# A change to a kernel

A Trainium2 kernel in raw Bass. Each change is traced through the code before it is run; then its result is given, and at the end why.

## The inputs

From the reference program:

~~~python
kernel_name = 'mk_adaln_d1_jaxref_r2_8bb737'
~~~

The reference program's inputs, by name, type and shape:

~~~text
L0_attn_x: float32 [8, 1024, 512]
L0_attn_time_decay: float32 [512]
L0_attn_time_first: float32 [512]
L0_attn_time_mix_key: float32 [1, 1, 512]
L0_attn_time_mix_value: float32 [1, 1, 512]
L0_attn_time_mix_receptance: float32 [1, 1, 512]
L0_attn_Wk: float32 [512, 512]
L0_attn_Wv: float32 [512, 512]
L0_attn_Wr: float32 [512, 512]
L0_attn_Wo: float32 [512, 512]
L0_attn_bo: float32 [512]
L0_ffn_w_gate: float32 [1408, 512]
L0_ffn_w_up: float32 [1408, 512]
L0_ffn_w_down: float32 [512, 1408]
L0_c: float32 [8, 512]
L0_wmod: float32 [512, 3072]
~~~

## The kernel

This version passes the check below. Parts that the changes do not touch are left out, as marked.

~~~python
import numpy as np
import concourse.bass as bass
from concourse import mybir
from contextlib import ExitStack
B, S, H, I = 8, 1024, 512, 1408
P = 128
BLOCK = 16
TILES = B * S // P
SEQ = S // P
KC = H // P
IC = I // P
CH = 2 * P
HALF = I // 2
NB, NBH = H // BLOCK, HALF // BLOCK
PIECE = HALF // 2
MODS = 6
EPS = 1e-5
SX, SW = 16.0, 256.0
SQ = 32.0
# ... lines 20 to 22 left out
CS_ROOT = float(np.float32(np.sqrt(0.19 * 2 ** 22)))
FIRST, LOOPED = 2, 7
def rwkv_swiglu_kernel(nc, x, time_decay, time_first, share_k, share_v, share_r, wk, wv, wr, wo, bo,
# ... lines 26 to 34 left out
    with ctx:
        def sb(name, shape, dt):
            return ctx.enter_context(nc.sbuf_tensor(name, shape, dt))
        def sem(name):
            return ctx.enter_context(nc.semaphore(name))
        w_gu = sb("w_gu", [P, KC, 2, 2, I], F16)
        w_dn = sb("w_dn", [P, 2, IC, H], F16)
        w_pr = sb("w_pr", [P, 4, 2, KC, H], F16)
        tab = sb("tab", [P, 4, H], F32)
        a_mod = sb("a_mod", [P, 2, KC, B], F32)
# ... lines 45 to 47 left out
        id32 = sb("id32", [P, P], F32)
        id16 = sb("id16", [P, P], F16)
        ones = sb("ones", [P, P], F16)
        bo3 = sb("bo3", [P, H], F16)
        mhalf = sb("mhalf", [P, 1], F32)
        zcol = sb("zcol", [P, KC], F32)
        xa = sb("xa", [P, 2, H], F32)
        st1 = sb("st1", [P, 16], F32)
        hT = sb("hT", [P, 2, KC, P + 1], F32)
        diff = sb("diff", [P, KC, P], F32)
        kin32 = sb("kin32", [P, 2, KC, P], F32)
        kin = sb("kin", [P, 2, 3, 2, KC, CH], F16)
# ... lines 60 to 64 left out
        carry = sb("carry", [P, 2, KC], F32)
        rw = sb("rw", [P, 2, 2, KC, CH], F16)
        x2 = sb("x2", [P, 4, H], F32)
        st2 = sb("st2", [P, 16], F32)
        hx = sb("hx", [P, H], F32)
        hxl = sb("hxl", [P, 2, H], F16)
        xT = sb("xT", [P, 2, KC, P], F16)
        tq = sb("tq", [P, HALF], F32)
        sq = sb("sq", [P, HALF], BF16)
        nq = sb("nq", [P, HALF], F16)
        sg = sb("sg", [P, 2, PIECE], F32)
        h2 = sb("h2", [P, 2, HALF], F32)
        h2l = sb("h2l", [P, 2, 2, HALF], F16)
        h2T = sb("h2T", [P, 2 * IC, P], F16)
        amax = sb("amax", [P, 3, NBH], F32)
        inv = sb("inv", [P, 3, NBH], F32)
        sneg = sb("sneg", [P, 3, NBH], F32)
        shi = sb("shi", [P, 3, NBH], BF16)
        slo = sb("slo", [P, 3, NBH], F16)
        bank = [ctx.enter_context(nc.psum_tensor(f"bank{i}", [P, 512], F32)) for i in range(8)]
        bank16 = [b[:, :].bitcast(F16) for b in bank]
        ps_k, ps_v, ps_r, ps_o, ps_t = bank[4], bank[5], bank[0], bank[6], bank[7]
# ... lines 87 to 95 left out
        wg_s, wg_v, wg_p, wg_t = (sem(n) for n in ("wg_s", "wg_v", "wg_p", "wg_t"))
        wg_c = sem("wg_c")
        wd_in, wd_s, wd_v, wd_p, wd_t = (sem(n) for n in ("wd_in", "wd_s", "wd_v", "wd_p", "wd_t"))
        wd_c = sem("wd_c")
# ... lines 100 to 104 left out
        ln1_v, ln1_p, ln1_s, ln1_t = (sem(n) for n in ("ln1_v", "ln1_p", "ln1_s", "ln1_t"))
        hT_s = sem("hT_s")
        mix_v = sem("mix_v")
        kinh_s, kinl_p = sem("kinh_s"), sem("kinl_p")
        kvr_t = sem("kvr_t")
        exp_s = sem("exp_s")
        cin_p, cout_p = sem("cin_p"), sem("cout_p")
        wkv_v = sem("wkv_v")
        rwh_s, rwl_p = sem("rwh_s"), sem("rwl_p")
        o_t, o_v, o_p, o_s = sem("o_t"), sem("o_v"), sem("o_p"), sem("o_s")
        aff_p = sem("aff_p")
        xq_v, xq_s, xq_p = sem("xq_v"), sem("xq_s"), sem("xq_p")
        xt_t, xt_s = sem("xt_t"), sem("xt_s")
        gu_t, sg_s = sem("gu_t"), sem("sg_s")
        h2_v = sem("h2_v")
        hq_v, hq_s, hq_p = sem("hq_v"), sem("hq_s"), sem("hq_p")
        ht_t, ht_s = sem("ht_t"), sem("ht_s")
        dn_t, fin_v = sem("dn_t"), sem("fin_v")
# ... lines 123 to 126 left out
        def apart(eng):
            eng.wait_ge(const_p, 1)
        def reach(eng, s, value):
# ... lines 130 to 132 left out
            if not isinstance(value, int) or value > 0:
                eng.wait_ge(s, value)
        def wait(eng, s, turn, k=None):
            t, j = turn
            per = PER[s]
            reach(eng, s, t * (SEQ * per) + (j * per + (per if k is None else k)))
        def wait_dma(eng, sems, turn):
            t, j = turn
            reach(eng, sems[j % len(sems)], t * (SEQ // len(sems) * 16) + (j // len(sems) + 1) * 16)
        def count(s, turn, k):
            return turn[0] * (SEQ * PER[s]) + (turn[1] * PER[s] + k)
        def at_seq(seq):
            return slice(seq, seq + 1) if isinstance(seq, int) else bass.ds(seq, 1)
        def tile_of(tiles, turn):
            return tiles[rows_of(turn), :]
        def rows_of(turn):
            t, j = turn
            return slice(j * P, (j + 1) * P) if isinstance(t, int) else bass.ds(t * (SEQ * P) + j * P, P)
        def mod_of(seq):
            return mod_dram[at_seq(seq)]
# ... lines 153 to 162 stand in the diff
            t, j = turn
            return not isinstance(t, int) or 0 <= j < TILES
        def later(turn, n):
            return turn[0], turn[1] + n
        def each_step(eng, step):
            for j in range(-6, FIRST):
                step((0, j))
            with eng.Fori(0, LOOPED) as t:
                for j in range(FIRST, FIRST + SEQ):
                    step((t, j))
            for j in range(FIRST + LOOPED * SEQ, TILES + 1):
                step((0, j))
        def scale_steps(eng, src, nb, slot, s, done):
            by_block = src.rearrange("p (j b) -> p b j", b=nb)
            cols = src.rearrange("p (j b) -> p j b", b=nb)
            a, r = amax[:, slot, 0:nb], inv[:, slot, 0:nb]
            nc.vector.tensor_reduce(a, by_block, AX.X, ALU.max, apply_absolute_value=True).then_inc(s, 1)
            reach(eng, s, done(1))
            nc.vector.tensor_scalar(r, a, TIE / 6.0, TINY, ALU.mult, ALU.max).then_inc(s, 1)
            reach(eng, s, done(2))
            nc.vector.reciprocal(r, r).then_inc(s, 1)
            reach(eng, s, done(3))
            nc.vector.tensor_tensor(cols, cols, r.unsqueeze(1).to_broadcast([P, BLOCK, nb]), ALU.mult).then_inc(s, 1)
        def round_steps(eng, src, nb, slot, hi, lo, s, done, scales_ready):
            n = nb * BLOCK
            nc.vector.scalar_tensor_tensor(tq[:, 0:n], sq[:, 0:n], C0, src, ALU.add, ALU.add).then_inc(s, 1)
            reach(eng, s, done(5))
            nc.vector.scalar_tensor_tensor(nq[:, 0:n], sq[:, 0:n], C0, tq[:, 0:n], ALU.add, ALU.subtract).then_inc(s, 1)
            reach(eng, s, done(6))
            scales_ready()
            q = nq[:, 0:n].rearrange("p (j b) -> p j b", b=nb)
            for part, scale in ((hi, shi), (lo, slo)):
                nc.vector.tensor_tensor(part.rearrange("p (j b) -> p j b", b=nb), q,
                                        scale[:, slot, 0:nb].unsqueeze(1).to_broadcast([P, BLOCK, nb]),
                                        ALU.mult).then_inc(s, 1)
        def square(src, n):
            return nc.scalar.activation(sq[:, 0:n], src, ACT.Square, scale=CS_ROOT)
        def scale_parts(eng, nb, slot, factor, s, done):
            n_, h_, l_ = sneg[:, slot, 0:nb], shi[:, slot, 0:nb], slo[:, slot, 0:nb]
            nc.gpsimd.tensor_scalar(n_, amax[:, slot, 0:nb], -factor / 6.0, -factor * TINY, ALU.mult, ALU.min).then_inc(s, 1)
            reach(eng, s, done(1))
            nc.gpsimd.tensor_copy(h_, n_).then_inc(s, 1)
            reach(eng, s, done(2))
            nc.gpsimd.tensor_tensor(l_, n_, h_, ALU.subtract).then_inc(s, 1)
        def norm_stats(eng, src, st, s, done, first):
            nc.vector.bn_stats(st[:, 0:6], src).then_inc(s, 1)
            value = done(first + 1)
            if not isinstance(value, int):
                value = eng.to_reg(value)
                apart(eng)
# ... lines 213 to 233 left out
        with nc.Block() as block:
# ... lines 235 to 285 left out
            def _(act):
                act.wait_ge(small_in, 16 * SMALL)
                nc.scalar.activation(cT, cT, ACT.Silu).then_inc(silu_s, 1)
# ... lines 289 to 291 left out
                nc.scalar.activation(decay[:, :], decay[:, :], ACT.Exp, scale=-1.0).then_inc(silu_s, 1)
                with act.Fori(0, KC) as r:
                    for m in range(4):
                        act.wait_ge(pr_t, r * 4 + (m + 1))
                        nc.scalar.activation(w_pr[:, m, 0, :, bass.ds(r * P, P)],
                                             bank[m][:, :].rearrange("p (k n) -> p k n", k=KC), ACT.Copy, scale=SW
                                             ).then_inc(pr_s, 1)
                with act.Fori(0, IC) as r:
                    for m in range(2):
                        act.wait_ge(wg_in[m], r * 16 + 16)
                        nc.scalar.copy(h2[:, m, 0:H].rearrange("p (j b) -> p j b", b=NB),
                                       xa[:, m, :].rearrange("p (b j) -> p j b", b=NB)).then_inc(wg_s, 1)
                        act.wait_ge(wg_v, r * 16 + (8 * m + 4))
                        square(h2[:, m, 0:H], H).then_inc(wg_s, 1)
                        act.wait_ge(wg_t, r * 2 + (m + 1))
                        for half in range(2):
                            nc.scalar.copy(gu_cols(m, half, r), gu_psum(m, half)).then_inc(wg_c, 1)
                with act.Fori(0, KC) as r:
                    act.wait_ge(wd_in, r * 16 + 16)
                    for m in range(2):
                        nc.scalar.copy(h2[:, m, :].rearrange("p (j b) -> p j b", b=NBH),
                                       stage[:, 0:I].rearrange("p (b m j) -> p m j b", b=NBH, m=2)[:, m]).then_inc(wd_s, 1)
                    for m in range(2):
                        act.wait_ge(wd_v, r * 16 + (8 * m + 4))
# ... lines 316 to 324 stand in the diff
                def link(ins):
                    k[0] += 1
                    ins.then_inc(mod_v, 1)
                    dve.wait_ge(mod_v, k[0])
                dve.wait_ge(const_p, 8)
                dve.wait_ge(small_in, 16 * SMALL)
                link(nc.vector.tensor_scalar(hx[:, :], hx[:, :], SQ * SW / 2.0 ** 6, None, ALU.mult))
                link(nc.vector.tensor_copy(hxl[:, 0, :], hx[:, :]))
                link(nc.vector.tensor_tensor(hx[:, :], hx[:, :], hxl[:, 0, :], ALU.subtract))
# ... lines 334 to 339 left out
                for m, to in enumerate((0, 1, 2, 4, 3, 5)):
                    row, src = modrow[:, to, :], bank[m][0:B, :]
                    if m in (3, 4):
                        row, src = row.rearrange("q (j b) -> q j b", b=NB), src.rearrange("q (b j) -> q j b", b=NB)
# ... lines 344 to 354 left out
                with dve.Fori(0, KC) as r:
                    for m in range(4):
                        dve.wait_ge(pr_s, r * 4 + (m + 1))
                        nc.vector.scalar_tensor_tensor(
                            w_pr[:, m, 1, :, bass.ds(r * P, P)], bank[m][:, :].rearrange("p (k n) -> p k n", k=KC), SW,
                            w_pr[:, m, 0, :, bass.ds(r * P, P)], ALU.mult, ALU.subtract).then_inc(pr_v, 1)
                with dve.Fori(0, IC) as r:
                    for m in range(2):
                        done = lambda n: r * 16 + (8 * m + n)
                        dve.wait_ge(wg_s, r * 4 + (2 * m + 1))
                        scale_steps(dve, h2[:, m, 0:H], NB, m, wg_v, done)
                        dve.wait_ge(wg_s, r * 4 + (2 * m + 2))
                        round_steps(dve, h2[:, m, 0:H], NB, m, h2l[:, 0, m, 0:H], h2l[:, 1, m, 0:H], wg_v, done,
                                    lambda: dve.wait_ge(wg_p, r * 6 + (3 * m + 3)))
                with dve.Fori(0, KC) as r:
                    for m in range(2):
                        done = lambda n: r * 16 + (8 * m + n)
                        dve.wait_ge(wd_s, r * 4 + (m + 1))
                        scale_steps(dve, h2[:, m, :], NBH, m, wd_v, done)
                        dve.wait_ge(wd_s, r * 4 + (m + 3))
                        round_steps(dve, h2[:, m, :], NBH, m, h2l[:, 0, m, :], h2l[:, 1, m, :], wd_v, done,
                                    lambda: dve.wait_ge(wd_p, r * 6 + (3 * m + 3)))
            @block.tensor
            def _(pe):
                pe.wait_ge(silu_s, 1)
                for m in range(MODS):
                    pe.wait_ge(wmod_in[m % 2], 16 * (m // 2 + 1))
                    for k in range(KC):
                        last = nc.tensor.matmul(bank[m][0:B, :], cT[:, k, :], wmod_tile[m % 2][:, k, :],
                                                start=(k == 0), stop=(k == KC - 1))
                    last.then_inc(mod_t, 1)
                pe.wait_ge(const_p, 8)
                pe.wait_ge(mod_v, ROWS_DONE)
                for n, m in enumerate((1, 0)):
                    for k in range(KC):
                        at = (n * KC + k) * B
                        last = nc.tensor.transpose(bank[7][:, at:at + B], modrow[:, m, k * P:(k + 1) * P], id32[0:B, 0:B])
                last.then_inc(mod_t, 1)
                with pe.Fori(0, KC) as r:
                    for m in range(4):
                        pe.wait_ge(pr_in[m], r * 16 + 16)
                        for k in range(KC):
                            last = nc.tensor.transpose(bank[m][:, k * P:(k + 1) * P], x2[:, m, k * P:(k + 1) * P], id32[:, :])
                        last.then_inc(pr_t, 1)
                with pe.Fori(0, IC) as r:
                    for m in range(2):
                        pe.wait_ge(wg_v, r * 16 + (8 * m + 8))
                        for k in range(KC):
                            for a in range(2):
                                at = (2 * k + a) * P
                                last = nc.tensor.transpose(bank16[4 + m][:, at:at + P], h2l[:, a, m, k * P:(k + 1) * P], id16[:, :])
                        last.then_inc(wg_t, 1)
                pe.wait_ge(pr_v, 16)
                with pe.Fori(0, KC) as r:
                    pe.wait_ge(wd_v, r * 16 + 16)
                    transpose_h2(wd_t)
        with nc.Block() as block:
            @block.sync
            def _(sp):
                def step(g):
# ... lines 415 to 427 left out
                    if runs(g) and j % SEQ == 0:
                        wait(sp, fin_v, o, 1)
                        sp.dma_start(tab[:, 3, :], mod_of(t + j // SEQ)[:, 3, :].to_broadcast([P, H])).then_inc(gb_in, 16)
                    if runs(o):
                        wait(sp, fin_v, o)
# ... lines 433 to 437 left out
            def _(pool):
                def step(g):
                    t, j = g
                    p = later(g, 2)
                    if runs(p):
                        cp, oc = (p[1] // 2) % 2, 2 * (p[1] % 2)
                        wait(pool, rwh_s, p)
                        nc.gpsimd.tensor_tensor(rw[:, cp, 1, oc:oc + 2, :], th[:, :, :], rw[:, cp, 0, oc:oc + 2, :],
                                                ALU.subtract).then_inc(rwl_p, 1)
                    p = later(g, 3)
                    if runs(p):
# ... lines 449 to 451 left out
                        for n, s in enumerate((num, den)):
                            if p[1] % SEQ < 2:
                                nc.gpsimd.memset(s[:, :, 0:1], 0.0).then_inc(cin_p, 1)
                            else:
                                nc.gpsimd.tensor_copy(s[:, :, 0:1], carry[:, n, oc:oc + 2].unsqueeze(2)).then_inc(cin_p, 1)
                    n = later(g, 5)
                    if runs(n):
                        wait(pool, ln1_v, n)
                        wait(pool, ln1_s, later(n, -1))
                        norm_factors(pool, st1, ln1_p, lambda k: count(ln1_p, n, k))
                    n = later(g, 4)
                    if runs(n):
                        cp, at = (n[1] // 2) % 2, (n[1] % 2) * P
                        for m in range(3):
                            wait(pool, kinh_s, n, m + 1)
# ... lines 467 to 475 stand in the diff
                        wait(pool, o_s, later(n, -1))
                        norm_factors(pool, st2, o_p, lambda k: count(o_p, n, k))
                        wait(pool, o_s, n)
                        reach(pool, tab_in, (t + (n[1] // SEQ + 1)) * 16)
# ... lines 480 to 485 stand in the diff
                    if runs(p):
                        oc = 2 * (p[1] % 2)
                        wait(pool, wkv_v, p, 5)
                        for n, s in enumerate((num, den)):
                            nc.gpsimd.tensor_copy(carry[:, n, oc:oc + 2].unsqueeze(2), s[:, :, CH:CH + 1]).then_inc(cout_p, 1)
# ... lines 491 to 536 stand in the diff
                        wait(act, kvr_t, p, 1)
                        nc.scalar.activation(ek[:, :, :], both(ps_k), ACT.Exp, scale=1.0 / (SX * SW)).then_inc(exp_s, 1)
                        wait(act, rwl_p, later(p, -1))
                        wait(act, kvr_t, p, 3)
                        nc.scalar.activation(th[:, :, :], both(ps_r), ACT.Tanh, scale=0.5 / (SX * SW)).then_inc(exp_s, 1)
# ... lines 542 to 561 stand in the diff
                            wait(act, ht_t, g, i + 1)
# ... lines 563 to 568 stand in the diff
                def step(g):
                    t, j = g
                    o = later(g, -1)
                    if runs(o):
                        wait(dve, dn_t, o)
                        reach(dve, gb_in, (t + (o[1] // SEQ + 1)) * 16)
                        nc.vector.scalar_tensor_tensor(tq[:, 0:H], ps_o[:, :], 1.0 / (SQ * SW), tab[:, 3, :],
                                                       ALU.mult, ALU.mult).then_inc(fin_v, 1)
                    n1, n4, n = later(g, 5), later(g, 4), later(g, 1)
                    p = later(g, 3)
                    if runs(n1):
                        wait_dma(dve, xa_in, n1)
                        wait(dve, ln1_p, later(n1, -1))
                        norm_stats(dve, xa[:, n1[1] % 2, :], st1, ln1_v, lambda k: count(ln1_v, n1, k), 0)
                    if runs(o):
                        wait(dve, fin_v, o, 1)
                        nc.vector.tensor_tensor(x2[:, o[1] % 4, :], tq[:, 0:H], x2[:, o[1] % 4, :], ALU.add).then_inc(fin_v, 1)
                    if runs(n4):
# ... lines 587 to 604 stand in the diff
                        reach(dve, tab_in, (t + (n[1] // SEQ + 1)) * 16)
                        nc.vector.scalar_tensor_tensor(tq[:, 0:H], ps_o[:, :], 1.0 / (SQ * SW), tab[:, 0, :],
                                                       ALU.mult, ALU.mult).then_inc(o_v, 1)
                        wait(dve, o_v, n, 1)
                        nc.vector.tensor_tensor(x2[:, n[1] % 4, :], tq[:, 0:H], x2[:, n[1] % 4, :], ALU.add).then_inc(o_v, 1)
                        wait(dve, o_v, n, 2)
# ... lines 611 to 631 stand in the diff
                    wait(dve, sg_s, g, i + 1)
                    nc.vector.scalar_tensor_tensor(h2[:, half, at:at + PIECE], bank[2 * (i % 2) + 1][:, 0:PIECE],
                                                   1.0 / (SQ * SW), sg[:, i % 2, :], ALU.mult, ALU.mult).then_inc(h2_v, 1)
                def mix(n):
                    q = n[1] % 2
                    now, before = hT[:, q, :, 1:P + 1], hT[:, q, :, 0:P]
                    wait(dve, hT_s, n)
                    nc.vector.tensor_tensor(diff[:, :, :], now, before, ALU.subtract).then_inc(mix_v, 1)
                    wait(dve, mix_v, n, 1)
                    for m in range(3):
                        at = (n[0], 3 * n[1] + m - 2)
# ... lines 643 to 645 left out
                        for k in range(KC):
                            nc.vector.scalar_tensor_tensor(kin32[:, (n[1] + m) % 2, k, :], diff[:, k, :], mixw[:, m, k:k + 1],
                                                           before[:, k, :], ALU.mult, ALU.add).then_inc(mix_v, 1)
                def wkv_scans(p):
                    oc = 2 * (p[1] % 2)
                    wait(dve, cin_p, p)
                    wait(dve, exp_s, p, 1)
                    wait(dve, kvr_t, p, 2)
# ... lines 654 to 660 left out
                def wkv_quotient(p):
                    oc = 2 * (p[1] % 2)
                    for n, (s, e) in enumerate(((num, ekv), (den, ek))):
                        for u in range(2):
                            wait(dve, wkv_v, p, 2 + 2 * n + u)
                            nc.vector.scalar_tensor_tensor(e[:, u, :], e[:, u, :], bonus[:, oc + u:oc + u + 1], s[:, u, 0:CH],
                                                           ALU.mult, ALU.add).then_inc(wkv_v, 1)
                    wait(dve, wkv_v, p, 9)
                    nc.vector.reciprocal(ek[:, :, :], ek[:, :, :]).then_inc(wkv_v, 1)
                    wait(dve, exp_s, p, 2)
                    nc.vector.scalar_tensor_tensor(th[:, :, :], th[:, :, :], 1.0, ekv[:, :, :], ALU.add, ALU.mult
                                                   ).then_inc(wkv_v, 1)
                    wait(dve, wkv_v, p, 11)
                    nc.vector.tensor_tensor(th[:, :, :], th[:, :, :], ek[:, :, :], ALU.mult).then_inc(wkv_v, 1)
                each_step(dve, step)
            @block.tensor
            def _(pe):
                def products(out, left, right):
                    n = len(left)
                    for k in range(n):
                        for i, (a, b) in enumerate(((0, 0), (0, 1), (1, 0))):
# ... lines 682 to 725 stand in the diff
                        tile = (t, 2 * (p[1] // 2) + 1)
                        wait(pe, kinh_s, tile)
                        wait(pe, kinl_p, tile)
                        wait(pe, exp_s, later(p, -1))
                        wait(pe, wkv_v, later(p, -1), 1)
                        for m, dst in enumerate((ps_k, ps_v, ps_r)):
                            if m == 2 and runs(g):
                                wait(pe, sg_s, g, 3)
                            for u in range(2):
                                ch = (oc + u) * P
                                last = products(dst[:, u * CH:(u + 1) * CH],
# ... lines 737 to 761 stand in the diff
        'L0_ffn_w_gate', 'L0_ffn_w_up', 'L0_ffn_w_down', 'L0_c', 'L0_wmod']
_OUTS = [((B, S, H), 'float32')]
def kernel(**inputs):
    import numpy as _np
    import concourse.bacc as _bacc
# ... lines 767 to 782 left out
~~~

## The check

Each version is built for the chip and then run in the instruction-level simulator with its race detector on. The run must end, and the outputs must be finite and agree with the reference within bounds. A version can fail by a data race, a semaphore race, a deadlock, NaN or inf, wrong values, a read of memory that it has not written, or a refusal by the build. The simulator fills memory that was never written with NaN and refuses most reads of bytes that still belong to an earlier tile.

## Change 1, to the kernel above

~~~diff
--- before.py
+++ after.py
@@ -153,10 +153,10 @@
         def both(ps):
             return ps[:, :].rearrange("p (u n) -> p u n", u=2)
         def transpose_h2(s):
-            rows = h2l[:, :, :, :].rearrange("p a h n -> p (a h n)")
+            rows = h2l[:, :, :, :].rearrange("p a h n -> p a (h n)")
             for n in range(2 * IC):
-                at = (n % 8) * P
-                last = nc.tensor.transpose(bank16[1 + n // 8][:, at:at + P], rows[:, n * P:(n + 1) * P], id16[:, :])
+                at, k, a = (n % 8) * P, n // 2, n % 2
+                last = nc.tensor.transpose(bank16[1 + n // 8][:, at:at + P], rows[:, a, k * P:(k + 1) * P], id16[:, :])
                 if n % 8 == 7 or n == 2 * IC - 1:
                     last.then_inc(s, 1)
         def runs(turn):
@@ -316,9 +316,10 @@
                         square(h2[:, m, :], HALF).then_inc(wd_s, 1)
                     for n in range(3):
                         act.wait_ge(wd_t, r * 3 + (n + 1))
-                        a, z = 8 * n, min(8 * n + 8, 2 * IC)
-                        nc.scalar.copy(w_dn[:, :, :, bass.ds(r * P, P)].rearrange("p a i n -> p (a i) n")[:, a:z, :],
-                                       bank16[1 + n][:, 0:(z - a) * P].rearrange("p (t n) -> p t n", n=P)).then_inc(wd_c, 1)
+                        a, z = 4 * n, min(4 * n + 4, IC)
+                        nc.scalar.copy(w_dn[:, :, a:z, bass.ds(r * P, P)].rearrange("p a i n -> p i a n"),
+                                       bank16[1 + n][:, 0:2 * (z - a) * P].rearrange("p (i a n) -> p i a n", a=2, n=P)
+                                       ).then_inc(wd_c, 1)
             @block.vector
             def _(dve):
                 k = [0]
@@ -467,9 +468,8 @@
                             nc.gpsimd.tensor_tensor(kin[:, cp, m, 1, :, at:at + P], kin32[:, (n[1] + m) % 2],
                                                     kin[:, cp, m, 0, :, at:at + P], ALU.subtract).then_inc(kinl_p, 1)
                     if runs(g):
-                        for m in range(2):
-                            wait(pool, hq_v, g, 8 * m + 1)
-                            scale_parts(pool, NBH, m, SQ, hq_p, lambda k: count(hq_p, g, 3 * m + k))
+                        wait(pool, hq_v, g, 1)
+                        scale_parts(pool, NBH, 0, SQ, hq_p, lambda k: count(hq_p, g, k))
                     n = later(g, 1)
                     if runs(n):
                         wait(pool, o_v, n)
@@ -480,6 +480,10 @@
                         nc.gpsimd.tensor_tensor(hx[:, :], hx[:, :], tab[:, 1, :], ALU.mult).then_inc(aff_p, 1)
                         wait(pool, aff_p, n, 1)
                         nc.gpsimd.tensor_tensor(hx[:, :], hx[:, :], tab[:, 2, :], ALU.add).then_inc(aff_p, 1)
+                    if runs(g):
+                        wait(pool, hq_v, g, 9)
+                        scale_parts(pool, NBH, 1, SQ, hq_p, lambda k: count(hq_p, g, 3 + k))
+                    if runs(n):
                         wait(pool, xq_v, n, 1)
                         scale_parts(pool, NB, 2, SQ, xq_p, lambda k: count(xq_p, n, k))
                     p = later(g, 3)
@@ -491,46 +495,50 @@
                 each_step(pool, step)
             @block.scalar
             def _(act):
+                def high_inputs(n):
+                    cp, at = (n[1] // 2) % 2, (n[1] % 2) * P
+                    wait(act, kvr_t, (n[0], 2 * (n[1] // 2) - 3))
+                    for m in range(3):
+                        wait(act, mix_v, n, 1 + 4 * (m + 1))
+                        nc.scalar.copy(kin[:, cp, m, 0, :, at:at + P], kin32[:, (n[1] + m) % 2]).then_inc(kinh_s, 1)
+                def silu(g, i):
+                    wait(act, gu_t, g, i + 1)
+                    if i >= 2:
+                        wait(act, h2_v, g, i - 1)
+                    nc.scalar.activation(sg[:, i % 2, :], bank[2 * (i % 2)][:, 0:PIECE], ACT.Silu,
+                                         scale=1.0 / (SQ * SW)).then_inc(sg_s, 1)
+                def square_half(g, m):
+                    wait(act, hq_v, g, 8 * m + 4)
+                    square(h2[:, m, :], HALF).then_inc(hq_s, 1)
                 def step(g):
                     t, j = g
-                    if runs(g):
-                        wait(act, xt_t, g)
-                        nc.scalar.copy(xT[:, :, :, :].rearrange("p a k n -> p (a k n)"), bank16[7][:, :]).then_inc(xt_s, 1)
-                    p = later(g, 2)
+                    n, p = later(g, 1), later(g, 2)
                     if runs(p):
                         cp, oc = (p[1] // 2) % 2, 2 * (p[1] % 2)
                         wait(act, o_t, (t, 2 * (p[1] // 2) - 3))
                         wait(act, wkv_v, p)
                         nc.scalar.copy(rw[:, cp, 0, oc:oc + 2, :], th[:, :, :]).then_inc(rwh_s, 1)
-                    n = later(g, 4)
-                    if runs(n):
-                        cp, at = (n[1] // 2) % 2, (n[1] % 2) * P
-                        wait(act, kvr_t, (t, 2 * (n[1] // 2) - 3))
-                        for m in range(3):
-                            wait(act, mix_v, n, 1 + 4 * (m + 1))
-                            nc.scalar.copy(kin[:, cp, m, 0, :, at:at + P], kin32[:, (n[1] + m) % 2]).then_inc(kinh_s, 1)
-                    n = later(g, 5)
-                    if runs(n):
-                        wait(act, ln1_p, n)
-                        nc.scalar.activation(xa[:, n[1] % 2, :], xa[:, n[1] % 2, :], ACT.Identity, scale=st1[:, 9:10],
+                    if runs(g):
+                        silu(g, 0)
+                        silu(g, 1)
+                    if runs(later(g, 4)):
+                        high_inputs(later(g, 4))
+                    q = later(g, 5)
+                    if runs(q):
+                        wait(act, ln1_p, q)
+                        nc.scalar.activation(xa[:, q[1] % 2, :], xa[:, q[1] % 2, :], ACT.Identity, scale=st1[:, 9:10],
                                              bias=st1[:, 11:12]).then_inc(ln1_s, 1)
                     if runs(g):
-                        for i in range(4):
-                            wait(act, gu_t, g, i + 1)
-                            if i >= 2:
-                                wait(act, h2_v, g, i - 1)
-                            nc.scalar.activation(sg[:, i % 2, :], bank[2 * (i % 2)][:, 0:PIECE], ACT.Silu,
-                                                 scale=1.0 / (SQ * SW)).then_inc(sg_s, 1)
-                            if i >= 2:
-                                m = i - 2
-                                wait(act, hq_v, g, 8 * m + 4)
-                                square(h2[:, m, :], HALF).then_inc(hq_s, 1)
-                    n = later(g, 1)
+                        square_half(g, 0)
+                        silu(g, 2)
                     if runs(n):
                         wait(act, o_p, n)
                         nc.scalar.activation(hx[:, :].rearrange("p (j b) -> p j b", b=NB),
                                              x2[:, n[1] % 4, :].rearrange("p (b j) -> p j b", b=NB), ACT.Identity,
                                              scale=st2[:, 9:10], bias=st2[:, 11:12]).then_inc(o_s, 1)
+                    if runs(g):
+                        silu(g, 3)
+                        square_half(g, 1)
                     p = later(g, 3)
                     if runs(p):
                         wait(act, wkv_v, later(p, -1))
@@ -542,20 +550,6 @@
                     if runs(n):
                         wait(act, xq_v, n, 4)
                         square(hx[:, :], H).then_inc(xq_s, 1)
-                    n = later(g, 5)
-                    if runs(n):
-                        q, seq = n[1] % 2, t + n[1] // SEQ
-                        wait(act, mix_v, later(n, -2))
-                        if n[1] % SEQ == 0:
-                            nc.scalar.copy(hT[:, q, :, 0:1], zcol[:, :].unsqueeze(2)).then_inc(hT_s, 1)
-                        else:
-                            wait(act, hT_s, later(n, -1))
-                            nc.scalar.copy(hT[:, q, :, 0:1], hT[:, 1 - q, :, P:P + 1]).then_inc(hT_s, 1)
-                        wait(act, ln1_t, n)
-                        for k in range(KC):
-                            nc.scalar.activation(hT[:, q, k, 1:P + 1], ps_t[:, k * P:(k + 1) * P], ACT.Identity,
-                                                 scale=a_mod[:, 0, k, at_seq(seq)], bias=a_mod[:, 1, k, at_seq(seq)]
-                                                 ).then_inc(hT_s, 1)
                     if runs(g):
                         wait(act, dn_t, later(g, -1))
                         for i in range(3):
@@ -563,6 +557,23 @@
                             a, z = 8 * i, min(8 * i + 8, 2 * IC)
                             nc.scalar.copy(h2T[:, a:z, :], bank16[1 + i][:, 0:(z - a) * P].rearrange("p (t n) -> p t n", n=P)
                                            ).then_inc(ht_s, 1)
+                    if runs(q):
+                        c, seq = q[1] % 2, t + q[1] // SEQ
+                        wait(act, mix_v, later(q, -2))
+                        if q[1] % SEQ == 0:
+                            nc.scalar.copy(hT[:, c, :, 0:1], zcol[:, :].unsqueeze(2)).then_inc(hT_s, 1)
+                        else:
+                            wait(act, hT_s, later(q, -1))
+                            nc.scalar.copy(hT[:, c, :, 0:1], hT[:, 1 - c, :, P:P + 1]).then_inc(hT_s, 1)
+                        wait(act, ln1_t, q)
+                        for k in range(KC):
+                            nc.scalar.activation(hT[:, c, k, 1:P + 1], ps_t[:, k * P:(k + 1) * P], ACT.Identity,
+                                                 scale=a_mod[:, 0, k, at_seq(seq)], bias=a_mod[:, 1, k, at_seq(seq)]
+                                                 ).then_inc(hT_s, 1)
+                    if runs(n):
+                        wait(act, gu_t, g)
+                        wait(act, xt_t, n)
+                        nc.scalar.copy(xT[:, :, :, :].rearrange("p a k n -> p (a k n)"), bank16[7][:, :]).then_inc(xt_s, 1)
                 each_step(act, step)
             @block.vector
             def _(dve):
@@ -587,18 +598,10 @@
                         mix(n4)
                     done = lambda k: count(hq_v, g, k)
                     if runs(g):
-                        for i in range(2):
-                            gated(g, i)
+                        gated(g, 0)
+                        gated(g, 1)
                         wait(dve, h2_v, g, 2)
                         scale_steps(dve, h2[:, 0, :], NBH, 0, hq_v, done)
-                        gated(g, 2)
-                        wait(dve, hq_s, g, 1)
-                        wait(dve, ht_t, later(g, -1))
-                        round_steps(dve, h2[:, 0, :], NBH, 0, h2l[:, 0, 0, :], h2l[:, 1, 0, :], hq_v, done,
-                                    lambda: wait(dve, hq_p, g, 3))
-                        gated(g, 3)
-                        wait(dve, h2_v, g, 4)
-                        scale_steps(dve, h2[:, 1, :], NBH, 1, hq_v, lambda k: done(8 + k))
                     if runs(n):
                         wait(dve, o_t, n)
                         wait_dma(dve, xr_in, n)
@@ -611,21 +614,30 @@
                         wait(dve, o_p, later(n, -1))
                         norm_stats(dve, x2[:, n[1] % 4, :], st2, o_v, lambda k: count(o_v, n, k), 2)
                     if runs(g):
+                        wait(dve, hq_s, g, 1)
+                        wait(dve, ht_t, later(g, -1))
+                        round_steps(dve, h2[:, 0, :], NBH, 0, h2l[:, 0, 0, :], h2l[:, 1, 0, :], hq_v, done,
+                                    lambda: wait(dve, hq_p, g, 3))
+                        gated(g, 2)
+                        gated(g, 3)
+                        wait(dve, h2_v, g, 4)
+                        scale_steps(dve, h2[:, 1, :], NBH, 1, hq_v, lambda k: done(8 + k))
+                    if runs(n):
+                        wait(dve, aff_p, n)
+                        scale_steps(dve, hx[:, :], NB, 2, xq_v, lambda k: count(xq_v, n, k))
+                    if runs(g):
                         wait(dve, hq_s, g, 2)
                         round_steps(dve, h2[:, 1, :], NBH, 1, h2l[:, 0, 1, :], h2l[:, 1, 1, :], hq_v,
                                     lambda k: done(8 + k), lambda: wait(dve, hq_p, g, 6))
                     if runs(p):
                         wkv_scans(p)
                     if runs(n):
-                        wait(dve, aff_p, n)
-                        scale_steps(dve, hx[:, :], NB, 2, xq_v, lambda k: count(xq_v, n, k))
-                    if runs(p):
-                        wkv_quotient(p)
-                    if runs(n):
                         wait(dve, xq_s, n)
                         wait(dve, xt_t, later(n, -1))
                         round_steps(dve, hx[:, :], NB, 2, hxl[:, 0, :], hxl[:, 1, :], xq_v,
                                     lambda k: count(xq_v, n, k), lambda: wait(dve, xq_p, n))
+                    if runs(p):
+                        wkv_quotient(p)
                 def gated(g, i):
                     half, at = i // 2, (i % 2) * PIECE
                     wait(dve, gu_t, g, i + 1)
@@ -682,44 +694,43 @@
                             last = nc.tensor.matmul(out, left[k][a], right[k][b], start=(k == 0 and i == 0),
                                                     stop=(k == n - 1 and i == 2))
                     return last
+                def project(t, n):
+                    cp, at = (n[1] // 2) % 2, (n[1] % 2) * P
+                    pair = (t, 2 * (n[1] // 2) + 1)
+                    wait(pe, rwh_s, pair)
+                    wait(pe, rwl_p, pair)
+                    wait(pe, fin_v, later(n, -2), 1)
+                    nc.tensor.matmul(ps_o[:, :], ones[:, :], bo3[:, :], start=True, stop=False)
+                    for k in range(KC):
+                        for i, (a, b) in enumerate(((0, 0), (0, 1), (1, 0))):
+                            last = nc.tensor.matmul(ps_o[:, :], rw[:, cp, a, k, at:at + P], w_pr[:, 3, b, k, :],
+                                                    start=False, stop=(k == KC - 1 and i == 2))
+                    last.then_inc(o_t, 1)
+                def gate_and_up(g, i):
+                    if i >= 2:
+                        wait(pe, sg_s, g, i - 1)
+                        wait(pe, h2_v, g, i - 1)
+                    at = (i // 2) * HALF + (i % 2) * PIECE
+                    for w in range(2):
+                        last = products(bank[2 * (i % 2) + w][:, 0:PIECE],
+                                        [[xT[:, a, k, :] for a in range(2)] for k in range(KC)],
+                                        [[w_gu[:, k, a, w, at:at + PIECE] for a in range(2)] for k in range(KC)])
+                    last.then_inc(gu_t, 1)
                 def step(g):
                     t, j = g
-                    if runs(g):
-                        wait(pe, xq_v, g)
-                        wait(pe, hT_s, later(g, 4)) if runs(later(g, 4)) else None
-                        for a in range(2):
-                            for k in range(KC):
-                                at = (a * KC + k) * P
-                                last = nc.tensor.transpose(bank16[7][:, at:at + P], hxl[:, a, k * P:(k + 1) * P], id16[:, :])
-                        last.then_inc(xt_t, 1)
+                    n = later(g, 1)
+                    if runs(g):
                         wait(pe, xt_s, g)
-                        for i in range(4):
-                            if i == 0:
-                                if runs(later(g, 2)):
-                                    wait(pe, exp_s, later(g, 2))
-                                wait(pe, ht_s, later(g, -1))
-                            if i >= 2:
-                                wait(pe, sg_s, g, i - 1)
-                                wait(pe, h2_v, g, i - 1)
-                            half, at = i // 2, (i // 2) * HALF + (i % 2) * PIECE
-                            for w in range(2):
-                                last = products(bank[2 * (i % 2) + w][:, 0:PIECE],
-                                                [[xT[:, a, k, :] for a in range(2)] for k in range(KC)],
-                                                [[w_gu[:, k, a, w, at:at + PIECE] for a in range(2)] for k in range(KC)])
-                            last.then_inc(gu_t, 1)
-                    n = later(g, 1)
-                    if runs(n):
-                        cp, at = (n[1] // 2) % 2, (n[1] % 2) * P
-                        pair = (t, 2 * (n[1] // 2) + 1)
-                        wait(pe, rwh_s, pair)
-                        wait(pe, rwl_p, pair)
-                        wait(pe, fin_v, later(g, -1), 1)
-                        nc.tensor.matmul(ps_o[:, :], ones[:, :], bo3[:, :], start=True, stop=False)
-                        for k in range(KC):
-                            for i, (a, b) in enumerate(((0, 0), (0, 1), (1, 0))):
-                                last = nc.tensor.matmul(ps_o[:, :], rw[:, cp, a, k, at:at + P], w_pr[:, 3, b, k, :],
-                                                        start=False, stop=(k == KC - 1 and i == 2))
-                        last.then_inc(o_t, 1)
+                        if runs(later(g, 2)):
+                            wait(pe, exp_s, later(g, 2))
+                        wait(pe, ht_s, later(g, -1))
+                        gate_and_up(g, 0)
+                        gate_and_up(g, 1)
+                    if runs(n):
+                        project(t, n)
+                    if runs(g):
+                        gate_and_up(g, 2)
+                        gate_and_up(g, 3)
                     p = later(g, 3)
                     if runs(p):
                         cp, oc = (p[1] // 2) % 2, 2 * (p[1] % 2)
@@ -737,25 +748,43 @@
                                                 [[w_pr[:, m, a, k, ch:ch + P] for a in range(2)] for k in range(KC)],
                                                 [[kin[:, cp, m, a, k, :] for a in range(2)] for k in range(KC)])
                             last.then_inc(kvr_t, 1)
-                    n = later(g, 5)
-                    if runs(n):
-                        wait(pe, ln1_s, n)
+                    if runs(g):
+                        wait(pe, sg_s, g)
+                        wait(pe, hq_v, g)
+                        transpose_h2(ht_t)
+                    q = later(g, 5)
+                    if runs(q):
+                        wait(pe, ln1_s, q)
                         if runs(g):
                             wait(pe, xt_s, g)
-                        wait(pe, hT_s, later(n, -1))
+                        wait(pe, hT_s, later(q, -1))
                         for k in range(KC):
-                            last = nc.tensor.transpose(ps_t[:, k * P:(k + 1) * P], xa[:, n[1] % 2, k * P:(k + 1) * P], id32[:, :])
+                            last = nc.tensor.transpose(ps_t[:, k * P:(k + 1) * P], xa[:, q[1] % 2, k * P:(k + 1) * P], id32[:, :])
                         last.then_inc(ln1_t, 1)
-                    if runs(g):
-                        wait(pe, hq_v, g)
-                        wait(pe, sg_s, g)
-                        wait(pe, h2_v, g)
-                        transpose_h2(ht_t)
-                        wait(pe, ht_s, g)
-                        if runs(later(g, 1)):
-                            wait(pe, o_v, later(g, 1), 1)
-                        products(ps_o[:, :], [[h2T[:, a * IC + k, :] for a in range(2)] for k in range(IC)],
-                                 [[w_dn[:, a, k, :] for a in range(2)] for k in range(IC)]).then_inc(dn_t, 1)
+                    if runs(g) and runs(n):
+                        wait(pe, o_v, n, 1)
+                    if runs(g):
+                        down(g, 0, 8)
+                    if runs(n):
+                        wait(pe, xq_v, n)
+                        if runs(q):
+                            wait(pe, hT_s, q)
+                        for a in range(2):
+                            for k in range(KC):
+                                at = (a * KC + k) * P
+                                last = nc.tensor.transpose(bank16[7][:, at:at + P], hxl[:, a, k * P:(k + 1) * P], id16[:, :])
+                        last.then_inc(xt_t, 1)
+                    if runs(g):
+                        down(g, 8, IC)
+                def down(g, first, end):
+                    for k in range(first, end):
+                        if k % 4 == 0:
+                            wait(pe, ht_s, g, k // 4 + 1)
+                        for i, (a, b) in enumerate(((0, 0), (0, 1), (1, 0))):
+                            last = nc.tensor.matmul(ps_o[:, :], h2T[:, 2 * k + a, :], w_dn[:, b, k, :],
+                                                    start=(k == 0 and i == 0), stop=(k == IC - 1 and i == 2))
+                    if end == IC:
+                        last.then_inc(dn_t, 1)
                 each_step(pe, step)
 _INS = ['L0_attn_x', 'L0_attn_time_decay', 'L0_attn_time_first', 'L0_attn_time_mix_key', 'L0_attn_time_mix_value',
         'L0_attn_time_mix_receptance', 'L0_attn_Wk', 'L0_attn_Wv', 'L0_attn_Wr', 'L0_attn_Wo', 'L0_attn_bo',
~~~

### Trace

1. The hunks, in order.
- `transpose_h2` now interleaves high and low parts: n maps to k = n//2, a = n%2, in banks 1 to 3.
- The set-up copy into `w_dn` unpacks that order.
- Pool splits the two `scale_parts` calls on h2. Slot 1 moves after the `aff_p` pair and before the slot 2 parts of xq.
- ACT reorders a whole step: silu pieces, `square_half`, the hx affine, the hT copies and the xT copy. It touches `sg`, `sq`, `hx`, `hT`, `xT` and banks 0 to 3 and 7.
- DVE moves the o/LN2 work between scale 0 and round 0, moves the hx scale before the round of half 1, and moves the hx round before the quotient. It touches `tq`, `sq`, `nq`, `h2`, `h2l` and `hx`.
- PE gains `project`, `gate_and_up` and `down`. The xT transposes move one step earlier (tile n = g+1), and the waits change on banks 6 and 7.

2. Set-up layout. With 2*IC = 22, n = 0..7 land in bank 1 as k = 0..3, a = 0,1; n = 8..15 in bank 2 as k = 4..7; n = 16..21 in bank 3 as k = 8..10. The copy uses a,z = 0,4 / 4,8 / 8,11 and `0:2*(z-a)*P`, that is 1024, 1024 and 768 columns, viewed "(i a n)". Source shape [128,4,2,128] matches destination `p i a n`. Each side has three free dimensions. The flat index 2k+a agrees, so `w_dn[:, a, k]` receives part a of chunk k.

3. Main layout. `h2T[:, a:z, :]` with 8i..8i+8 stores index 2k+a. `down` reads `h2T[:, 2 * k + a, :]` and waits for `ht_s` k//4+1, so k = 0 waits 1, k = 4 waits 2, k = 8 waits 3. `down(g,0,8)` ends at k = 7 without an increment; `down(g,8,IC)` ends at k = 10 with `stop` and `dn_t`. The transposes placed between them write bank 7, and the accumulation is in bank 6. One start flag per group holds.

4. Bank 6. `project` for n = g+1 waits `fin_v` of n-2 = g-1, count 1, which is the DVE read of the previous down product. `down(g)` waits `o_v` of n, count 1, the read of the projection. At g = 63 no n runs. The preceding `wait(pe, hq_v, g)` covers the `fin_v` read of tile 62, because DVE waits on `fin_v` o,1 before it emits half-step work of tile 63. Ordered.

5. Bank 7. In step g PE writes `ps_t` for q = g+5 after `xt_s` of g and `hT_s` of q-1. It then waits `hT_s` of q before the xT transposes of n. ACT reads in the same order. At g = -1, n = 0 and q = 4 the same chain holds, and `gu_t` of g = -1 needs 0, so nothing is waited for. At g = 59, q = 64 does not run, and `hT_s` of 63 was waited for in step 58. `xT` is overwritten only after `gu_t` of g reaches all four pieces. No conflict here.

6. Banks 0 to 3. `transpose_h2` waits `sg_s` g (silu reads of banks 0 and 2) and `hq_v` g, which follows every `gated` read of banks 1 and 3. The ps_r product in bank 0 waits `sg_s` g,3, that is silu(2). The next gate, in step g+1, waits `exp_s` of g+3 and `ht_s` of g. These close.

7. Does the new order deadlock? Chain for g = 0: PE gates 0,1; ACT silu 0,1; DVE gated 0,1 and scale 0; PE project; DVE o work and stats; Pool `norm_factors`. ACT does square 0, silu 2, then waits `o_p` n, which needs only `o_v` n. Silu 3 follows, then DVE gated 3 and scale 1. Pool runs the affine after `o_s` n, then `hq_v` 9. DVE round 0 needs `hq_p` 3 from Pool's first call, made before the LN2 work. DVE scale of hx needs `aff_p`, earlier on Pool. ACT's exp needs `kvr_t`, whose PE block needs only `sg_s` g,3. No cycle appears in the printed lines.

8. The shared scratch `sq` has one copy, `[P, HALF]`. In the main block the writers are ACT: `square_half(g, 0)`, `square_half(g, 1)` and `square(hx[:, :], H)`. Readers are DVE: both `scalar_tensor_tensor` lines of each `round_steps`. Every overwrite needs the previous round's reads behind it.
- `square_half(g, 1)` waits `hq_v` 8*1+4 = 12. DVE emits counts 9 to 12 after round 0 (5 to 8), so round 0's reads are behind it.
- `square_half(g+1, 0)` waits `hq_v` of g+1, count 4, emitted after the hx round in DVE order. Closed.

9. That leaves `square(hx)`. It waits only `wait(act, xq_v, n, 4)`. On DVE the order is now:
`scale_steps(dve, hx[:, :], NB, 2, xq_v, ...)`, then `wait(dve, hq_s, g, 2)`, then `round_steps(dve, h2[:, 1, :], ...)`.
So `xq_v` count 4 is emitted before the round of half 1 reads `sq[:, 0:704]`. In the earlier order the half 1 round came before the hx scale, and count 4 implied that those reads were over. Now it implies nothing about them.

10. Is some other wait in between on ACT? After `square_half(g, 1)` come `wait(act, wkv_v, later(p, -1))`, `kvr_t` p,1, the exp, `rwl_p` of p-1, `kvr_t` p,3 and the tanh, then `square(hx)`. `wkv_v` of p-1 was completed by the quotient in step g-1. `rwl_p` of p-1 = g+2 is Pool's subtraction near the start of step g. The PE block before `kvr_t` p waits `kinh_s`, `kinl_p`, `exp_s` of p-1, `wkv_v` of p-1 and `sg_s` g,3. The earlier gates wait `sg_s` and `h2_v` up to 2, and `project` waits `rwh_s`, `rwl_p` and `fin_v`. None is incremented after the DVE half 1 round; PE's `wait(pe, hq_v, g)` sits after the kvr block. At g near the end p does not run, and even these waits vanish.

11. Values for g = 0, n = 1: `hq_s` reaches 2 when the half 1 square has completed. DVE may then read `sq`, while ACT's next `sq` write, 512 of the same columns, needs only `xq_v` count 4 of tile 1, already given. DVE's second read waits for its own `hq_v` 13, widening the window. ACT write against DVE read of SBUF has no ordering; the engines synchronize only through semaphores, as the Trainium skill's architecture overview states.

12. Remaining scratch. `tq` and `nq` are DVE-only and their uses stay sequential. `h2l` half 0 is rewritten after `ht_t` of g-1. `hxl` waits `xt_t` of n-1. `hT[:, c]` waits `mix_v` of q-2. `shi` and `slo` slots 0 and 1 are rewritten after `hq_v` of the new tile, past the old rounds. No second fault is found.

13. Weighing: layout, banks and liveness hold. The unordered pair on `sq` exists in every step where g and n both run, from g = 0. Overwritten squares could also give wrong rounding and so wrong values, but the race detector should meet the unordered pair first. The forecast is a data race on `sq` between ACT's `square(hx)` and DVE's rounding of h2 half 1.

Verdict before the run: it fails with a data race (chance of passing: 4 in 100).

### Result

The version failed with a data race.

~~~text
RaceCondition: Single-core race (core 0)
WRITE(sq) without proper synchronization with prior op READ(sq) which is DVE instruction #430, but this WRITE is only synchronized with DVE instructions through #428.
Prior Instruction I-5875 : DVE TensorScalarPtr wait:S[hq_v]>=13 out=[dt.float16@nq_set:[[704, 128], [1, 704]]] in=[dt.bfloat16@sq_set:[[704, 128], [1, 704]], 4613734, dt.float32@tq_set:[[704, 128], [1, 704]]] op0=AluOpType.add reverse0=False op1=AluOpType.subtract reverse1=False apply_transpose=False is_tensor_scalar_addr=False is_scalar_tensor_tensor=True is_tensor_tensor_scan=False negate_second_output=False  update:S[hq_v]++1
Current Instruction I-3528 : ACT Activation wait:S[xq_v]>=12 out=[dt.bfloat16@sq_set:[[704, 128], [1, 512]]] in=[dt.float32@hx_set:[[512, 128], [1, 512]], 0, 892.7025146484375, 0] func=ActivationFunctionType.Square  update:S[xq_s]++1
~~~

## Trying a fix

Steps 9 to 11 found this fault. ACT `square(hx)` for n = 1 waits `xq_v>=12`, tile 1's count 4, synchronized through DVE #428 only. DVE #430, waiting `hq_v>=13` in tile 0's half 1 round, still reads `sq`. The write needs tile g's `hq_v` count 14.

~~~diff
--- before.py
+++ after.py
@@ -550,4 +550,5 @@
                     if runs(n):
                         wait(act, xq_v, n, 4)
+                        wait(act, hq_v, g, 14)
                         square(hx[:, :], H).then_inc(xq_s, 1)
                     if runs(g):
~~~

Count 14 is given by the second and last DVE read of `sq` in the half 1 round. That read needs `square_half(g, 1)`, earlier on ACT, and no Pool scale for half 1, so no cycle closes. Counts 15 and 16 follow a DVE wait for 14. At g = -1 the value is -2 and `reach` skips it. The remaining risk is a later hidden fault or something in left-out lines. Chance of passing: 88 in 100.

The patched version passed the check.

The patched version passes, so the recorded race is gone in the simulator; no chip ran it. The added wait cures the fault: ACT's hx square now starts behind the last half 1 read of `sq`, and no later than the hazard requires. It gives up only the overlap of that square with the half 1 reads, and keeps change 1's order. The try's value of -2 takes 16 counts of `hq_v` per tile, as the printed increments give; the table `PER` itself is in left-out lines.

## Why change 1 failed

The deciding rule is that one engine's write to SBUF must be ordered by semaphores, directly or through a chain, after another engine's earlier read of the same bytes. The Trainium skill's architecture overview calls unsynced concurrent access to the same memory a real hazard.

In the kernel before change 1, DVE's half 1 round stood before the hx scale, so the wait on that scale protected `sq` as well. A chip could round h2 with hx's squares (not run).

The trace in hindsight. The forecast was right, and steps 9 to 11 decided it.

Step 7 is false where it says of `kvr_t` "whose PE block needs only `sg_s` g,3". That block also waits for `kinh_s`, `kinl_p`, `exp_s` of p-1 and `wkv_v` of p-1, as step 10 itself lists. Step 7 is also false where it says that `o_p` n "needs only `o_v` n": before `norm_factors` Pool also runs `wait(pool, o_s, later(n, -1))`, which ACT satisfied in the step before. The conclusion of no cycle survives.

The patched version keeps the order of change 1 and adds one ACT wait. Its pass settles, for the simulator, the doubts about deadlock, banks 6 and 7 and the interleaved layout. No second fault showed.

To carry over. When a change moves one producer chain ahead of another on an engine, check each scratch buffer both chains share: a wait on the moved chain's count no longer proves by itself that the other chain's reads are finished.
